# Modulated causal attention, then six windowed-attention and gated feed-forward layers

A Trainium2 kernel in raw Bass, and a series of changes to it. Each change is traced through the code, then its result is given.

The kernel runs causal attention over eight batch entries, then six layers of windowed attention and a gated feed-forward block, and adds a gated residual at the end. Work is recorded in one `Queue` per engine: each signalled instruction raises that engine's semaphore by one and returns a token, and a later instruction names the tokens it must wait for. DMAs are issued from SP and count in sixteens on a `Slot`. Two contexts in `C`, one for even and one for odd batch entries, hold their own SBUF buffers and a ring of four PSUM banks, and `together` records their generators step by step in turn. Each `Place` carries a `free` list of the tokens that must have passed before it may be overwritten.

## The inputs

The reference program's inputs, by name, type and shape:

~~~text
L0_attn_x: float32 [8, 512, 128]
L0_attn_Wq: float32 [128, 1024]
L0_attn_Wk: float32 [128, 1024]
L0_attn_Wv: float32 [128, 1024]
L0_attn_Wo: float32 [1024, 128]
L0_attn_bo: float32 [128]
L0_ffn_Wqkv: float32 [6, 128, 3072]
L0_ffn_q_scale: float32 [6, 64]
L0_ffn_k_scale: float32 [6, 64]
L0_ffn_Wo: float32 [6, 1024, 128]
L0_ffn_ln_g: float32 [6, 128]
L0_ffn_ln_b: float32 [6, 128]
L0_ffn_W1: float32 [6, 128, 682]
L0_ffn_b1: float32 [6, 682]
L0_ffn_W2: float32 [6, 341, 128]
L0_ffn_b2: float32 [6, 128]
L0_c: float32 [8, 128]
L0_wmod: float32 [128, 768]
~~~

## The kernel

This version passes the check below.

~~~python
from contextlib import ExitStack
import numpy as np
import concourse.bass as bass
from concourse import mybir
F32 = mybir.dt.float32
BF16 = mybir.dt.bfloat16
ALU = mybir.AluOpType
ACT = mybir.ActivationFunctionType
AXX = mybir.AxisListType.X
NB = 8
S = 512
D = 128
NH = 16
DH = 64
L = 6
W = 32
NT = S // 128
FF = 341
FP = [128, 128, FF - 256]
NEG = -1e30
LN2 = 0.6931471805599453
V_BO, V_LAYER, V_B1 = 0, 1, 5
V_COLS = 1 + L * 10
class Queue:
    def __init__(self, name, sem):
        self.name, self.sem, self.count, self.items, self.waited = name, sem, 0, [], {}
    def wait(self, *tokens):
        need = {}
        for t in tokens:
            if t is not None and t[1] > need.get(t[0], (None, 0))[1]:
                need[t[0]] = t
        for key, t in need.items():
            if self.waited.get(key, 0) < t[1]:
                self.waited[key] = t[1]
                self.items.append(("wait", t[2], t[1]))
    def do(self, fn, *tokens, signal=True):
        self.wait(*tokens)
        if signal:
            self.count += 1
            self.items.append(("do", fn, self.sem, 1))
            return (self.name, self.count, self.sem)
        self.items.append(("do", fn, None, 0))
        return None
    def dma(self, slot, out, in_, *tokens):
        self.wait(*tokens)
        slot.count += 16
        self.items.append(("do", lambda e: e.dma_start(out, in_), slot.sem, 16))
        return (slot.name, slot.count, slot.sem)
    def play(self, eng):
        for it in self.items:
            if it[0] == "wait":
                eng.wait_ge(it[1], it[2])
            else:
                ins = it[1](eng)
                if it[2] is not None:
                    ins.then_inc(it[2], it[3])
class Slot:
    def __init__(self, name, sem):
        self.name, self.sem, self.count = name, sem, 0
class Place:
    def __init__(self, ap):
        self.ap, self.free = ap, []
class Ring:
    def __init__(self, places):
        self.places, self.at = places, 0
    def take(self):
        p = self.places[self.at % len(self.places)]
        self.at += 1
        return p
def constants():
    f = np.float32
    pos = np.arange(S)
    half = np.arange(0, DH, 2, dtype=f)
    inv = (f(1.0) / np.power(f(10000.0), half / f(DH))).astype(f)
    freqs = (pos.astype(f)[:, None] * inv[None, :]).astype(f).astype(np.float64)
    base = ((half + f(0.4 * DH)) / f(1.4 * DH)).astype(f).astype(np.float64)
    scale = base[None, :] ** ((pos - S // 2) / (W // 2))[:, None]
    cos, sin = np.cos(freqs), np.sin(freqs)
    rows = []
    for s in (8.0 * scale, 1.0 / scale):
        rows.append((np.concatenate([cos * s, cos * s], -1), np.concatenate([-sin * s, sin * s], -1)))
    tab = np.zeros((2, 128, NT, 2, DH), f)
    for qk in range(2):
        for cs in range(2):
            tab[cs, :, :, qk, :] = rows[qk][cs].reshape(NT, 128, DH).transpose(1, 0, 2)
    p = np.arange(128)[:, None]
    r = np.arange(64)[None, :]
    pw = p % W
    ok = np.where(r < W, pw <= r, (r - W) <= pw)
    first = ok & ~((p < W) & (r < W))
    mp = np.where(ok, 0.0, NEG)
    mp0 = np.where(first, 0.0, NEG)
    maskp = np.stack([np.concatenate([np.tile(mp0, (1, 4)), np.tile(mp, (1, 4))], 1), np.tile(mp, (1, 8))], 1)
    j = np.arange(128)[:, None]
    i = np.arange(160)[None, :]
    maskt = np.tile(np.where((j <= i) & (i <= j + W), 0.0, NEG), (1, 2))
    q = np.arange(128)[:, None]
    k = np.arange(128)[None, :]
    maskaq = np.where(k <= q, 0.0, NEG)
    maskak = np.where(k >= q, 0.0, NEG)
    masks = np.concatenate([maskp.reshape(128, 1024), maskt, maskaq, maskak, np.eye(128)], 1).astype(f)
    sel = np.repeat(np.eye(8), 128, 1).astype(f)
    mats = np.concatenate([np.eye(128), np.eye(128) - 1.0 / 128, np.full((128, 128), 1.0 / 128)], 1).astype(f)
    return {"tab": tab.reshape(2, 128, NT * 2 * DH), "masks": masks, "sel": sel, "mats": mats}
def program(nc, xt, wqt, wkt, wv, wo, wqkv, wof, w1, w2, vecs, scl, ct, wmod, tab, masks, sel, mats, out):
    ctx = ExitStack()
    with ctx:
        def sb(name, shape, dt=F32):
            return ctx.enter_context(nc.sbuf_tensor(name, shape, dt))
        def sem(name):
            return ctx.enter_context(nc.semaphore(name))
        PE = Queue("pe", sem("s_pe"))
        AC = Queue("act", sem("s_act"))
        DV = Queue("dve", sem("s_dve"))
        GP = Queue("pool", sem("s_pool"))
        SP = Queue("sync", None)
        def slot(name):
            return Slot(name, sem("s_" + name))
        t_mats = sb("t_mats", [128, 384])
        ident, center, mean = t_mats[:, 0:128], t_mats[:, 128:256], t_mats[:, 256:384]
        t_masks = sb("t_masks", [128, 1024 + 320 + 384], BF16)
        maskp = [t_masks[:, 512 * n:512 * n + 512] for n in range(2)]
        maskt = t_masks[:, 1024:1344]
        maskaq, maskak, identb = (t_masks[:, 1344 + 128 * n:1472 + 128 * n] for n in range(3))
        t_sel = sb("t_sel", [8, 8 * 128], BF16)
        t_tab = [sb(f"t_tab{n}", [128, NT, 2, DH]) for n in range(2)]
        t_rot = [sb(f"t_rot{n}", [128, NT, 2, DH]) for n in range(2)]
        t_scl = sb("t_scl", [128, 2, DH])
        t_vec = sb("t_vec", [128, V_COLS])
        t_mod = sb("t_mod", [128, 6, NB])
        t_ct = sb("t_ct", [128, 3, NB])
        xb = sb("xb", [128, NB, S + 1])
        xn = sb("xn", [128, NB, S])
        wbig = sb("wbig", [128, 3 * 1024])
        wout = sb("wout", [128, 8, 128])
        w1r = sb("w1r", [128, 2 * FF])
        w2r = sb("w2r", [128, 3, 128])
        b1s = sb("b1s", [128, 6])
        class Ctx:
            pass
        C = []
        for n in range(2):
            c = Ctx()
            c.qt = [Place(sb(f"qt{n}{x}", [128, 4, W + S])) for x in "qk"]
            c.qh = [Place(sb(f"qh{n}{x}", [128, 4, W + S], BF16)) for x in "qk"]
            c.v = Place(sb(f"v{n}", [128, NT, 8, 65]))
            c.pt = Ring([Place(sb(f"pt{n}{i}", [128, 8 * 160])) for i in range(2)])
            c.wk = Ring([Place(sb(f"wk{n}{i}", [128, 512])) for i in range(6)])
            c.ot = Place(sb(f"ot{n}", [128, 4, S]))
            c.acc = Place(sb(f"acc{n}", [128, S]))
            c.ngm = Place(sb(f"ngm{n}", [8, S + W], BF16))
            c.sm = Ring([Place(sb(f"sm{n}{i}", [128, 32])) for i in range(12)])
            c.ps = Ring([Place(ctx.enter_context(nc.psum_tensor(f"ps{n}{i}", [128, 512], F32))) for i in range(4)])
            C.append(c)
        def mm(o, l, r, *tokens, start=True, stop=True, signal=False, **kw):
            return PE.do(lambda e: e.matmul(o, l, r, start=start, stop=stop, skip_group_check=True, **kw),
                         *tokens, signal=signal)
        def tr(o, i, idn, *tokens, signal=False):
            return PE.do(lambda e: e.transpose(o, i, idn), *tokens, signal=signal)
        def act(o, i, f, *tokens, **kw):
            return AC.do(lambda e: e.activation(o, i, f, **kw), *tokens)
        def tt(q, o, a, b, op, *tokens):
            return q.do(lambda e: e.tensor_tensor(o, a, b, op), *tokens)
        def ts(q, o, a, s1, s2, o0, o1, *tokens):
            if o1 is None:
                return q.do(lambda e: e.tensor_scalar(o, a, s1, None, o0), *tokens)
            return q.do(lambda e: e.tensor_scalar(o, a, s1, s2, o0, o1), *tokens)
        def copy(q, o, i, *tokens):
            return q.do(lambda e: e.tensor_copy(o, i), *tokens)
        def reduce(o, i, op, *tokens):
            return DV.do(lambda e: e.tensor_reduce(o, i, AXX, op), *tokens)
        def recip(o, i, *tokens):
            return DV.do(lambda e: e.reciprocal(o, i), *tokens)
        def fill(o, value, *tokens):
            return DV.do(lambda e: e.memset(o, value), *tokens)
        def stt(o, a, s, b, o0, o1, *tokens):
            return DV.do(lambda e: e.scalar_tensor_tensor(out=o, in0=a, scalar=s, in1=b, op0=o0, op1=o1), *tokens)
        s_c = slot("const")
        st_masks = C[0].qt[0].ap.rearrange("p a b -> p (a b)")[:, 0:1728]
        st_sel = C[1].qt[0].ap.rearrange("p a b -> p (a b)")[0:8, 0:1024]
        for o, i in ((t_mats[:, :], mats), (st_masks, masks), (st_sel, sel),
                     (t_tab[0][:, :, :, :].rearrange("p a b c -> p (a b c)"), tab[0]),
                     (t_tab[1][:, :, :, :].rearrange("p a b c -> p (a b c)"), tab[1]),
                     (t_vec[:, :], vecs), (t_ct[:, 0, :], ct)):
            const_in = SP.dma(s_c, o, i)
        s_x = slot("x")
        for b in range(NB):
            x_in = SP.dma(s_x, xb[:, b, 0:S], xt[b])
        s_wa = slot("wa")
        wqk_in = SP.dma(s_wa, wbig[:, 0:1024].rearrange("p (a c) -> p a c", a=8), wqt.rearrange("(a p) c -> p a c", p=128))
        wqk_in = SP.dma(s_wa, wbig[:, 1024:2048].rearrange("p (a c) -> p a c", a=8), wkt.rearrange("(a p) c -> p a c", p=128))
        wqk_in = wv_in = SP.dma(s_wa, wbig[:, 2048:3072], wv)
        s_wo = slot("wo")
        wo_in = SP.dma(s_wo, wout[:, :, :], wo.rearrange("(a p) c -> p a c", p=128))
        s_wm = slot("wm")
        wmod_t = xn[:, 0, :]
        wm_in = SP.dma(s_wm, xn[:, 0:2, 0:384], wmod.rearrange("p (a c) -> p a c", a=2))
        pads = [copy(DV, t_masks[:, :], st_masks, const_in), copy(DV, t_sel[:, :], st_sel)]
        t_eps = sb("t_eps", [128, 2])
        pads.append(fill(t_eps[:, 0:1], 1e-5, *pads))
        pads.append(fill(t_eps[:, 1:2], 10.0 * LN2))
        for c in C:
            for k in range(2):
                for t in (c.qt[k].ap, c.qh[k].ap):
                    pads.append(fill(t[:, :, S:S + W] if k == 0 else t[:, :, 0:W], 0.0))
            pads.append(fill(c.ngm.ap[:, S:S + W], 0.0))
            pads.append(fill(c.v.ap[:, :, :, 64:65], 1.0))
        ready = pads[-1]
        def tables(name):
            AC.do(lambda e: e.preload_act_table_set(name), signal=False)
        tables("natural_log_exp_and_others")
        ex = act(t_ct[:, 1, :], t_ct[:, 0, :], ACT.Exp, const_in, ready, scale=-1.0)
        a1 = ts(DV, t_ct[:, 1, :], t_ct[:, 1, :], 1.0, None, ALU.add, None, ex)
        a1 = recip(t_ct[:, 2, :], t_ct[:, 1, :], a1)
        silu = tt(DV, t_ct[:, 1, :], t_ct[:, 0, :], t_ct[:, 2, :], ALU.mult, a1)
        bank = C[0].ps.take()
        for j in range(6):
            pm = mm(bank.ap[:, 8 * j:8 * j + 8], xn[:, j // 3, 128 * (j % 3):128 * (j % 3) + 128], t_ct[:, 1, :],
                    silu, wm_in, start=(j == 0), stop=(j == 5), signal=True)
        mod = copy(DV, t_mod[:, :, :].rearrange("p a b -> p (a b)"), bank.ap[:, 0:48], pm)
        bank.free = [mod]
        for j in (1, 4):
            mod = ts(DV, t_mod[:, j, :], t_mod[:, j, :], 1.0, None, ALU.add, None, mod)
        for j in (2, 5):
            g = t_mod[:, j, :]
            m1 = ts(DV, t_ct[:, 0, :], g, 0.0, None, ALU.is_ge, None, mod)
            m1 = ts(DV, t_ct[:, 0, :], t_ct[:, 0, :], 2.0, -1.0, ALU.mult, ALU.add, m1)
            m2 = ts(DV, t_ct[:, 2, :], g, -1.0, None, ALU.mult, None, m1)
            m2 = tt(DV, t_ct[:, 2, :], t_ct[:, 2, :], g, ALU.max, m2)
            m2 = ts(DV, t_ct[:, 2, :], t_ct[:, 2, :], 0.25, None, ALU.max, None, m2)
            mod = tt(DV, g, t_ct[:, 0, :], t_ct[:, 2, :], ALU.mult, m2)
        mods = mod
        pm_wm = pm
        afold = xn[:, 4:8, :].rearrange("p a b -> p (a b)")
        fold = []
        for g in range(4):
            bank_e, bank_o = C[g % 2].ps.take(), C[g % 2].ps.take()
            for r in range(4):
                h = 4 * g + r
                bk = (bank_e, bank_o)[h % 2]
                rows = slice(64 * (h % 2), 64 * (h % 2) + 64)
                pm = mm(bk.ap[:, 128 * (r // 2):128 * (r // 2) + 128],
                        wbig[rows, 128 * (h // 2):128 * (h // 2) + 128],
                        wbig[rows, 1024 + 128 * (h // 2):1152 + 128 * (h // 2)], wqk_in, *bk.free,
                        signal=True)
            dst = afold[:, 512 * g:512 * g + 512].rearrange("p (a e c) -> p a e c", a=2, e=2)
            for e_, bk in enumerate((bank_e, bank_o)):
                f = act(dst[:, :, e_, :], bk.ap[:, 0:256].rearrange("p (a c) -> p a c", a=2), ACT.Copy, pm, scale=0.125)
                bk.free = [f]
            fold.append(f)
        fold = fold[-1]
        x_ready = {b: x_in for b in range(NB)}
        x_read = {b: [] for b in range(NB)}
        def rsqrt(c, src, dst, tmp, shift, *tokens):
            sc, bi = (2.0 ** 20, t_eps[:, 1:2]) if shift else (1.0, 0.0)
            a = act(tmp, src, ACT.Ln, *tokens, scale=sc)
            a = act(dst, tmp, ACT.Exp, a, scale=-0.5, bias=bi)
            d = tt(DV, tmp, dst, dst, ALU.mult, a)
            d = tt(DV, tmp, tmp, src, ALU.mult, d)
            d = ts(DV, tmp, tmp, -0.5, 1.5, ALU.mult, ALU.add, d)
            return tt(DV, dst, dst, tmp, ALU.mult, d)
        def layernorm(c, src, dst, t_src, *dst_free):
            pc, pv = c.ps.take(), c.ps.take()
            ctr = mm(pc.ap[:, :], center, src, t_src, *pc.free, signal=True)
            wq, wr, wt = c.wk.take(), c.wk.take(), c.wk.take()
            sq = act(wq.ap[:, :], pc.ap[:, :], ACT.Square, ctr, *wq.free)
            var = mm(pv.ap[:, :], mean, wq.ap[:, :], sq, *pv.free, signal=True)
            v = ts(DV, wr.ap[:, :], pv.ap[:, :], 1e-5, None, ALU.add, None, var, *wr.free)
            pv.free = [v]
            r = rsqrt(c, wr.ap[:, :], wq.ap[:, :], wt.ap[:, :], False, v, *wt.free)
            done = tt(DV, dst, pc.ap[:, :], wq.ap[:, :], ALU.mult, r, *dst_free)
            pc.free, wq.free, wr.free, wt.free = [done, sq], [done], [done], [done]
            return done, ctr
        def finish_heads(c, half, o_place, t, o_done):
            bank = c.ps.take()
            for i in range(4):
                p = tr(bank.ap[:, 128 * i:128 * i + 128], o_place.ap[:, 128 * i:128 * i + 128], ident,
                       o_done, *bank.free, signal=(i == 3))
            o_place.free = [p]
            e = act(c.ot.ap[:, :, 128 * t:128 * t + 128], bank.ap[:, :].rearrange("p (a b) -> p a b", a=4), ACT.Copy,
                    p, *c.ot.free)
            bank.free = [e]
            return e
        def project_out(c, b, half, ot_done, w_in, emit):
            bank = c.ps.take()
            for i in range(4):
                p = mm(bank.ap[:, :], wout[:, 4 * half + i, :], c.ot.ap[:, i, :], ot_done, w_in, *bank.free,
                       start=(i == 0), stop=(i == 3), signal=(i == 3))
            c.ot.free = [p]
            if half == 0:
                a = act(c.acc.ap[:, :], bank.ap[:, :], ACT.Copy, p, *c.acc.free)
                bank.free = [a]
                c.acc_done = a
                return p
            s = tt(DV, c.acc.ap[:, :], bank.ap[:, :], c.acc.ap[:, :], ALU.add, p, c.acc_done)
            bank.free = [s]
            c.acc.free = [emit(s)]
            return p
        def v_chunk(c, src, t, wcols, t_src, w_in):
            bank = c.ps.take()
            p = mm(bank.ap[:, :], src[:, 128 * t:128 * t + 128], wbig[:, wcols:wcols + 512], t_src, w_in, *bank.free,
                   signal=True)
            v = act(c.v.ap[:, t, :, 0:64], bank.ap[:, :].rearrange("p (h d) -> p h d", h=8), ACT.Copy,
                    p, ready, *c.v.free)
            bank.free = [v]
            return p, v
        def causal(c, b):
            ht, hh = c.qt[1].ap[:, 0, 0:S], c.qh[1].ap[:, 0, 0:S]
            done, read = layernorm(c, xb[:, b, 0:S], ht, x_ready[b], *c.qt[1].free, *c.qh[1].free)
            hdone = ts(DV, ht, ht, t_mod[:, 1, b:b + 1], t_mod[:, 0, b:b + 1], ALU.mult, ALU.add, done, mods)
            hcast = copy(DV, hh, ht, hdone)
            yield
            last = None
            for half in range(2):
                for t in range(NT):
                    p, v_done = v_chunk(c, ht, t, 2048 + 512 * half, hdone, wv_in)
                c.v.free = []
                yield
                o_half = c.obig
                for g in range(2):
                    yt, yh = c.qt[0].ap, c.qh[0].ap
                    for r in range(4):
                        h = 8 * half + 4 * g + r
                        bank = c.ps.take()
                        p = mm(bank.ap[:, :], afold[:, 128 * h:128 * h + 128], ht, hdone, fold, *bank.free, signal=True)
                        y1 = act(yt[:, r, 0:S], bank.ap[:, :], ACT.Copy, p, *c.qt[0].free)
                        y2 = copy(DV, yh[:, r, 0:S], yt[:, r, 0:S], y1, *c.qh[0].free)
                        bank.free = [y1]
                    c.qt[0].free, c.qh[0].free = [], []
                    yield
                    m = c.sm.take()
                    for i in range(NT):
                        for r in range(4):
                            bank = c.ps.take()
                            n = 128 * (i + 1)
                            mm(bank.ap[:, 0:n], yh[:, r, 128 * i:128 * i + 128], hh[:, 0:n], y2, hcast, *bank.free,
                               start=True, stop=False)
                            p = mm(bank.ap[:, n - 128:n], identb, maskaq, start=False, stop=True, signal=True)
                            mx = reduce(m.ap[:, 4 * i + r:4 * i + r + 1], bank.ap[:, 0:n], ALU.max, p, *m.free)
                            bank.free = [mx]
                        yield
                    c.qh[0].free = [p]
                    bank = c.ps.take()
                    for i in range(NT):
                        p = tr(bank.ap[0:4, 128 * i:128 * i + 128], m.ap[:, 4 * i:4 * i + 4], ident, mx, *bank.free,
                               signal=(i == NT - 1))
                    m.free = [p]
                    ng = act(c.ngm.ap[0:4, 0:S], bank.ap[0:4, :], ACT.Copy, p, *c.ngm.free, scale=-1.0)
                    bank.free = [ng]
                    yield
                    for r in range(4):
                        h8 = 4 * g + r
                        pt = c.pt.take()
                        off = 0
                        offs = []
                        for j in range(NT):
                            n = S - 128 * j
                            bank = c.ps.take()
                            mm(bank.ap[:, 0:n], ht[:, 128 * j:128 * j + 128], yt[:, r, 128 * j:S], y1, hdone,
                               *bank.free, start=True, stop=False)
                            mm(bank.ap[:, 0:n], t_sel[0:4, 128 * r:128 * r + 128], c.ngm.ap[0:4, 128 * j:S], ng,
                               start=False, stop=False)
                            p = mm(bank.ap[:, 0:128], identb, maskak, start=False, stop=True, signal=True)
                            ex = act(pt.ap[:, off:off + n], bank.ap[:, 0:n], ACT.Exp, p, *pt.free)
                            bank.free = [ex]
                            offs.append(off)
                            off += n
                        yield
                        bank = c.ps.take()
                        first = True
                        for i in range(NT):
                            for j in range(i + 1):
                                at = offs[j] + 128 * (i - j)
                                p = mm(bank.ap[:, 65 * i:65 * i + 65], pt.ap[:, at:at + 128], c.v.ap[:, j, h8, :],
                                       ex, v_done, *bank.free, start=first, stop=(i == NT - 1 and j == i),
                                       signal=(i == NT - 1 and j == i))
                                first = False
                        pt.free = [p]
                        rc = c.sm.take()
                        pv = bank.ap[:, 0:260].rearrange("p (a b) -> p a b", a=4)
                        d = recip(rc.ap[:, 0:4], pv[:, :, 64], p, *rc.free)
                        o = tt(DV, o_half.ap[:, :, 64 * r:64 * r + 64], pv[:, :, 0:64],
                               rc.ap[:, 0:4].unsqueeze(2).to_broadcast([128, 4, 64]), ALU.mult, d, *o_half.free, mods, pm_wm)
                        rc.free = [o]
                        bank.free = [o]
                        yield
                    c.qt[0].free = [p]
                    c.ngm.free = [p]
                    c.v.free = [p]
                    for tp in range(2):
                        bank = c.ps.take()
                        for y in range(4):
                            t, i = 2 * tp + y // 2, y % 2
                            p = tr(bank.ap[:, 128 * y:128 * y + 128], o_half.ap[:, t, 128 * i:128 * i + 128], ident, o,
                                   *bank.free, signal=(y == 3))
                        e = act(c.ot.ap[:, 2 * g:2 * g + 2, 256 * tp:256 * tp + 256].rearrange(
                            "p a (t n) -> p t a n", t=2), bank.ap[:, :].rearrange("p (t a n) -> p t a n", t=2, a=2),
                            ACT.Copy, p, *c.ot.free)
                        bank.free = [e]
                    o_half.free = [p]
                c.ot.free = []
                yield
                def emit(s):
                    z = ts(DV, c.acc.ap[:, :], c.acc.ap[:, :], t_vec[:, V_BO:V_BO + 1], t_mod[:, 2, b:b + 1],
                           ALU.add, ALU.mult, s)
                    z = tt(DV, xb[:, b, 0:S], xb[:, b, 0:S], c.acc.ap[:, :], ALU.add, z, read)
                    c.x1 = z
                    return z
                last = project_out(c, b, half, e, wo_in, emit)
                yield
            c.qt[1].free, c.qh[1].free = [last], [last]
            x1 = c.x1
            wp = c.wk.take()
            keep = SP.dma(s_x1[b], x1d[b], xb[:, b, 0:S], x1)
            done, read = layernorm(c, xb[:, b, 0:S], wp.ap[:, :], x1, *wp.free)
            z = fill(xb[64:128, b, 0:1], 0.0, read, keep)
            a = ts(DV, xb[0:64, b, 0:S], wp.ap[0:64, :], t_mod[0:64, 4, b:b + 1], t_mod[0:64, 3, b:b + 1],
                   ALU.mult, ALU.add, done, keep)
            a2 = ts(DV, xb[64:128, b, 1:S + 1], wp.ap[64:128, :], t_mod[64:128, 4, b:b + 1],
                    t_mod[64:128, 3, b:b + 1], ALU.mult, ALU.add, done, z)
            wp.free = [a2]
            x_ready[b] = a2
            kept[b] = keep
            yield
        def local(c, b, li):
            src = xb[:, b, :]
            xt_ = x_ready[b]
            for half in range(2):
                for k in range(2):
                    col = 1024 * k + 512 * half
                    for t in range(NT):
                        bank = c.ps.take()
                        p = mm(bank.ap[:, :], src[:, 128 * t:128 * t + 128], wbig[:, col:col + 512], xt_, c.w_in,
                               *bank.free, signal=True)
                        wn, wu, ww = c.wk.take(), c.wk.take(), c.wk.take()
                        s1, s2, s3 = c.sm.take(), c.sm.take(), c.sm.take()
                        sq = act(ww.ap[:, :], bank.ap[:, :], ACT.Square, p, *ww.free)
                        ss = reduce(s1.ap[:, 0:8], ww.ap[:, :].rearrange("p (h d) -> p h d", h=8), ALU.add, sq, *s1.free)
                        ss = ts(DV, s1.ap[:, 0:8], s1.ap[:, 0:8], 1e-24, None, ALU.max, None, ss)
                        rn = rsqrt(c, s1.ap[:, 0:8], s2.ap[:, 0:8], s3.ap[:, 0:8], True, ss, *s2.free, *s3.free)
                        q3 = lambda a: a.rearrange("p (h d) -> p h d", h=8)
                        n = tt(DV, q3(wn.ap[:, :]), q3(bank.ap[:, :]),
                               s2.ap[:, 0:8].unsqueeze(2).to_broadcast([128, 8, 64]), ALU.mult, rn, *wn.free)
                        bank.free = [n, sq]
                        for s_ in (s1, s2, s3):
                            s_.free = [n]
                        u = tt(DV, q3(wu.ap[:, :]), q3(wn.ap[:, :]),
                               t_rot[0][:, t, k, :].unsqueeze(1).to_broadcast([128, 8, 64]), ALU.mult,
                               n, c.rot, *wu.free)
                        q4 = lambda a: a.rearrange("p (h e d) -> p h e d", h=8, e=2)
                        v = n
                        for e_ in range(2):
                            v = tt(GP, q4(ww.ap[:, :])[:, :, e_, :], q4(wn.ap[:, :])[:, :, 1 - e_, :],
                                   t_rot[1][:, t, k, 32 * e_:32 * e_ + 32].unsqueeze(1).to_broadcast([128, 8, 32]),
                                   ALU.mult, v, ss, c.rot, n)
                        w_ = tt(GP, wu.ap[:, :], wu.ap[:, :], ww.ap[:, :], ALU.add, v, u)
                        wn.free, ww.free = [u, v], [w_]
                        yield
                        bank = c.ps.take()
                        for i in range(4):
                            p = tr(bank.ap[:, 128 * i:128 * i + 128], wu.ap[:, 128 * i:128 * i + 128], ident, w_,
                                   *bank.free, signal=(i == 3))
                        wu.free = [p]
                        o = W if k else 0
                        b3 = bank.ap[:, :].rearrange("p (a b) -> p a b", a=4)
                        e1 = act(c.qt[k].ap[:, :, o + 128 * t:o + 128 * t + 128], b3, ACT.Copy, p, ready, *c.qt[k].free)
                        e2 = copy(DV, c.qh[k].ap[:, :, o + 128 * t:o + 128 * t + 128],
                                  c.qt[k].ap[:, :, o + 128 * t:o + 128 * t + 128], e1, ready, *c.qh[k].free)
                        bank.free = [e1]
                    c.qt[k].free, c.qh[k].free = [], []
                qk32, qk16 = e1, e2
                for t in range(NT):
                    p, v_done = v_chunk(c, src, t, 2048 + 512 * half, xt_, c.w_in)
                c.v.free = []
                x_read[b] = [p]
                yield
                m = c.sm.take()
                for tp in range(2):
                    be, bo = c.ps.take(), c.ps.take()
                    for bk in (be, bo):
                        mm(bk.ap[:, :], identb, maskp[tp], *bk.free, start=True, stop=False)
                    for tq in range(2):
                        t = 2 * tp + tq
                        for i in range(4):
                            for e_, bk in enumerate((be, bo)):
                                rows = slice(64 * e_, 64 * e_ + 64)
                                for g in range(4):
                                    o = 256 * tq + 64 * i
                                    last = tq == 1 and i == 3 and g == 3
                                    p = mm(bk.ap[32 * g:32 * g + 32, o:o + 64],
                                           c.qh[0].ap[rows, i, 128 * t + 32 * g:128 * t + 32 * g + 32],
                                           c.qh[1].ap[rows, i, 128 * t + 32 * g:128 * t + 32 * g + 64], qk16,
                                           start=False, stop=last, signal=last,
                                           tile_position=(64 * e_, 32 * g))
                    for e_, bk in enumerate((be, bo)):
                        mx = reduce(m.ap[:, 16 * tp:16 * tp + 16].rearrange("p (t e i) -> p t e i", t=2, e=2)[:, :, e_, :],
                                    bk.ap[:, :].rearrange("p (t i r) -> p t i r", t=2, i=4), ALU.max, p, *m.free)
                        bk.free = [mx]
                    yield
                c.qh[0].free, c.qh[1].free = [p], [p]
                bank = c.ps.take()
                for t in range(NT):
                    p = tr(bank.ap[0:8, 128 * t:128 * t + 128], m.ap[:, 8 * t:8 * t + 8], ident, mx, *bank.free,
                           signal=(t == NT - 1))
                m.free = [p]
                ng = act(c.ngm.ap[:, 0:S], bank.ap[0:8, :], ACT.Copy, p, *c.ngm.free, scale=-1.0)
                bank.free = [ng]
                yield
                prev = None
                for t in range(NT):
                    pt = c.pt.take()
                    exps = {}
                    for pair in range(2):
                        banks = (c.ps.take(), c.ps.take())
                        for bk in banks:
                            mm(bk.ap[:, 0:320], identb, maskt, *bk.free, start=True, stop=False)
                        for e_, bk in enumerate(banks):
                            for y in range(2):
                                r = 4 * e_ + 2 * pair + y
                                mm(bk.ap[:, 160 * y:160 * y + 160], t_sel[0:8, 128 * r:128 * r + 128],
                                   c.ngm.ap[:, 128 * t:128 * t + 160], ng, start=False, stop=False)
                        for y in range(2):
                            for e_, bk in enumerate(banks):
                                rows = slice(64 * e_, 64 * e_ + 64)
                                i = 2 * pair + y
                                p = mm(bk.ap[:, 160 * y:160 * y + 160],
                                       c.qt[1].ap[rows, i, W + 128 * t:W + 128 * t + 128],
                                       c.qt[0].ap[rows, i, 128 * t:128 * t + 160], qk32,
                                       start=False, stop=(y == 1), signal=(y == 1))
                        for e_, bk in enumerate(banks):
                            r = 4 * e_ + 2 * pair
                            ex = act(pt.ap[:, 160 * r:160 * r + 320], bk.ap[:, 0:320], ACT.Exp, p, *pt.free)
                            bk.free = [ex]
                        yield
                    banks = (c.ps.take(), c.ps.take())
                    for e_, bk in enumerate(banks):
                        for i in range(4):
                            r = 4 * e_ + i
                            h8 = 2 * i + e_
                            p = mm(bk.ap[:, 65 * i:65 * i + 65], pt.ap[:, 160 * r:160 * r + 128],
                                   c.v.ap[:, t, h8, :], ex, v_done, *bk.free, start=(i == 0),
                                   stop=(i == 3), signal=(i == 3))
                    if prev is not None:
                        for e_, bk in enumerate(banks):
                            for i in range(4):
                                r = 4 * e_ + i
                                h8 = 2 * i + e_
                                p = mm(bk.ap[0:32, 65 * i:65 * i + 65],
                                       prev.ap[96:128, 160 * r + 128:160 * r + 160], c.v.ap[96:128, t - 1, h8, :],
                                       start=False, stop=(i == 3), signal=(i == 3), tile_position=(96, 0))
                        prev.free = [p]
                    prev = pt
                    wo_ = c.wk.take()
                    for e_, bk in enumerate(banks):
                        rc = c.sm.take()
                        pv = bk.ap[:, 0:260].rearrange("p (a b) -> p a b", a=4)
                        d = recip(rc.ap[:, 0:4], pv[:, :, 64], p, *rc.free)
                        o = tt(DV, wo_.ap[:, :].rearrange("p (i e d) -> p i e d", i=4, e=2)[:, :, e_, :], pv[:, :, 0:64],
                               rc.ap[:, 0:4].unsqueeze(2).to_broadcast([128, 4, 64]), ALU.mult, d, *wo_.free)
                        rc.free = [o]
                        bk.free = [o]
                    yield
                    e = finish_heads(c, half, wo_, t, o)
                prev.free = [p]
                c.qt[0].free, c.qt[1].free, c.ngm.free, c.v.free = [p], [p], [p], [p]
                c.ot.free = []
                def emit(s):
                    a = tt(DV, xb[0:64, b, 0:S], xb[0:64, b, 0:S], c.acc.ap[0:64, :], ALU.add, s, xt_, *x_read[b])
                    a = tt(DV, xb[64:128, b, 1:S + 1], xb[64:128, b, 1:S + 1], c.acc.ap[64:128, :], ALU.add, s)
                    c.x1 = a
                    return a
                last = project_out(c, b, half, e, c.wo_in, emit)
                wo_read.append(last)
                yield
            done, read = layernorm(c, xb[:, b, 0:S], xn[:, b, :], c.x1, *xn_free[b])
            x_ready[b], x_read[b] = c.x1, [read]
            xn_ready[b] = done
            yield
        def feed(c, b, li):
            us = []
            for j in range(3):
                n = FP[j]
                ba, bg = c.ps.take(), c.ps.take()
                mm(ba.ap[0:n, :], w1r[:, 128 * j:128 * j + n], xn[:, b, :], xn_ready[b], c.w1_in, *ba.free)
                p = mm(bg.ap[0:n, :], w1r[:, FF + 128 * j:FF + 128 * j + n], xn[:, b, :], *bg.free, signal=True)
                g, u = c.wk.take(), c.wk.take()
                ge = act(g.ap[0:n, :], bg.ap[0:n, :], ACT.Gelu, p, c.b1_in, *g.free, bias=b1s[0:n, 3 + j:4 + j])
                ud = stt(u.ap[0:n, :], ba.ap[0:n, :], b1s[0:n, j:j + 1], g.ap[0:n, :], ALU.add, ALU.mult, ge, *u.free)
                bg.free, ba.free, g.free = [ge], [ud], [ud]
                us.append((u, ud))
                yield
            xn_free[b] = [p]
            bank = c.ps.take()
            for j in range(3):
                n = FP[j]
                p = mm(bank.ap[:, :], w2r[0:n, j, :], us[j][0].ap[0:n, :], us[j][1], c.w2_in, *bank.free,
                       start=(j == 0), stop=(j == 2), signal=(j == 2))
                us[j][0].free = [p]
            us[0][0].free = us[1][0].free = us[2][0].free = [p]
            w2_read.append(p)
            b2 = t_vec[:, V_LAYER + 10 * li + 2:V_LAYER + 10 * li + 3]
            a = stt(xb[0:64, b, 0:S], bank.ap[0:64, :], b2[0:64, :], xb[0:64, b, 0:S], ALU.add, ALU.add, p,
                    x_ready[b], *x_read[b])
            a = stt(xb[64:128, b, 1:S + 1], bank.ap[64:128, :], b2[64:128, :], xb[64:128, b, 1:S + 1],
                    ALU.add, ALU.add, p)
            bank.free = [a]
            x_ready[b] = a
            x_read[b] = []
            yield
        def together(works):
            live = [(lambda ws: (y for w in ws for y in w))(ws) for ws in works]
            step = 0
            while live:
                for g in list(live):
                    try:
                        next(g)
                    except StopIteration:
                        live.remove(g)
        s_x1 = [slot(f"x1_{b}") for b in range(NB)]
        x1d = nc.dram_tensor("x1_keep", [NB, 128, S], F32).ap()
        kept = {}
        xn_free = {b: [] for b in range(NB)}
        xn_ready = {}
        for n, c in enumerate(C):
            c.n = n
            c.obig = Place(xn[:, 2 * n:2 * n + 2, :].rearrange("p a (b d) -> p (a b) d", b=2))
        together([[causal(C[n], b) for b in range(n, NB, 2)] for n in range(2)])
        fold_read = [PE_last for PE_last in [(PE.name, PE.count, PE.sem)]]
        for b in range(NB):
            xn_free[b] = list(fold_read)
        s_w1, s_w2, s_scl = slot("w1"), slot("w2"), slot("scl")
        wo_read, w2_read = [], []
        rot = None
        b1d = None
        for li in range(L):
            big_free = fold_read if li == 0 else qkv_read
            w_in = SP.dma(s_wa, wbig[:, :], wqkv[li], *big_free)
            wo_in2 = SP.dma(s_wo, wout[:, :, :], wof[li].rearrange("(a p) c -> p a c", p=128), *big_free)
            scl_in = SP.dma(s_scl, t_scl[:, :, :].rearrange("p a b -> p (a b)"), scl[li], rot)
            w1_in = SP.dma(s_w1, w1r[:, :], w1[li], *w2_read, b1d)
            for j in range(3):
                w2_in = SP.dma(s_w2, w2r[0:FP[j], j, :], w2[li, 128 * j:128 * j + FP[j], :], *w2_read)
            r1 = tt(GP, t_rot[0][:, :, :, :], t_tab[0][:, :, :, :],
                    t_scl[:, :, :].unsqueeze(1).to_broadcast([128, NT, 2, DH]), ALU.mult, scl_in, const_in, *big_free)
            for e_ in range(2):
                rot = tt(GP, t_rot[1][:, :, :, 32 * e_:32 * e_ + 32], t_tab[1][:, :, :, 32 * e_:32 * e_ + 32],
                         t_scl[:, :, 32 * (1 - e_):32 * (1 - e_) + 32].unsqueeze(1).to_broadcast([128, NT, 2, 32]),
                         ALU.mult, r1)
            bank = C[0].ps.take()
            vl = V_LAYER + 10 * li
            for k in range(2):
                for j in range(3):
                    n = FP[j]
                    pb = mm(bank.ap[0:n, 3 * k + j:3 * k + j + 1], w1r[:, FF * k + 128 * j:FF * k + 128 * j + n],
                            t_vec[:, vl + 1:vl + 2], w1_in, *bank.free, start=(k == 0 and j == 0), stop=True,
                            signal=True)
            for k in range(2):
                tt(DV, b1s[:, 3 * k:3 * k + 2], bank.ap[:, 3 * k:3 * k + 2], t_vec[:, vl + 4 + 3 * k:vl + 6 + 3 * k],
                   ALU.add, pb, *w2_read)
                b1d = tt(DV, b1s[0:FP[2], 3 * k + 2:3 * k + 3], bank.ap[0:FP[2], 3 * k + 2:3 * k + 3],
                         t_vec[0:FP[2], vl + 6 + 3 * k:vl + 7 + 3 * k], ALU.add)
            bank.free = [b1d]
            w1s = ts(DV, w1r[:, :], w1r[:, :], t_vec[:, vl:vl + 1], None, ALU.mult, None, b1d)
            for c in C:
                c.w_in, c.wo_in, c.rot, c.w1_in, c.b1_in, c.w2_in = w_in, wo_in2, rot, w1s, b1d, w2_in
            wo_read.clear()
            tables("natural_log_exp_and_others")
            together([[local(C[n], b, li) for b in range(n, NB, 2)] for n in range(2)])
            tables("gelu_and_others")
            qkv_read = [(PE.name, PE.count, PE.sem), (GP.name, GP.count, GP.sem), (DV.name, DV.count, DV.sem)]
            w2_read.clear()
            together([[feed(C[n], b, li) for b in range(n, NB, 2)] for n in range(2)])
            b1d = w2_read[-1]
        s_out, s_x1r = slot("out"), slot("x1r")
        for b in range(NB):
            back = SP.dma(s_x1r, xn[:, b, :], x1d[b], kept[b], *xn_free[b])
        for b in range(NB):
            z = stt(xn[0:64, b, :], xb[0:64, b, 0:S], t_mod[0:64, 5, b:b + 1], xn[0:64, b, :], ALU.mult, ALU.add,
                    back, x_ready[b])
            z = stt(xn[64:128, b, :], xb[64:128, b, 1:S + 1], t_mod[64:128, 5, b:b + 1], xn[64:128, b, :],
                    ALU.mult, ALU.add)
            o = SP.dma(s_out, out[b], xn[:, b, :], z)
        SP.wait(o)
        block = ctx.enter_context(nc.Block())
        @block.sync
        def _(e):
            SP.play(e)
        @block.tensor
        def _(e):
            PE.play(e)
        @block.scalar
        def _(e):
            AC.play(e)
        @block.vector
        def _(e):
            DV.play(e)
        @block.gpsimd
        def _(e):
            GP.play(e)
def kernel(**inputs):
    import concourse.bacc as _bacc
    from concourse.bass_utils import run_bass_kernel_spmd as _run
    a = {k: np.asarray(v) for k, v in inputs.items()}
    f = np.float32
    vecs = np.zeros((128, V_COLS), f)
    vecs[:, V_BO] = a["L0_attn_bo"]
    for li in range(L):
        o = V_LAYER + 10 * li
        vecs[:, o] = a["L0_ffn_ln_g"][li]
        vecs[:, o + 1] = a["L0_ffn_ln_b"][li]
        vecs[:, o + 2] = a["L0_ffn_b2"][li]
        for k in range(2):
            for j in range(3):
                vecs[0:FP[j], o + 4 + 3 * k + j] = a["L0_ffn_b1"][li][FF * k + 128 * j:FF * k + 128 * j + FP[j]]
    scl = np.concatenate([a["L0_ffn_q_scale"], a["L0_ffn_k_scale"]], 1)
    arrays = {
        "xt": a["L0_attn_x"].transpose(0, 2, 1),
        "wqt": a["L0_attn_Wq"].T, "wkt": a["L0_attn_Wk"].T, "wv": a["L0_attn_Wv"], "wo": a["L0_attn_Wo"],
        "wqkv": a["L0_ffn_Wqkv"], "wof": a["L0_ffn_Wo"], "w1": a["L0_ffn_W1"], "w2": a["L0_ffn_W2"],
        "vecs": vecs, "scl": np.broadcast_to(scl[:, None, :], (L, 128, 2 * DH)), "ct": a["L0_c"].T, "wmod": a["L0_wmod"],
    }
    arrays.update(constants())
    arrays = {k: np.ascontiguousarray(v) for k, v in arrays.items()}
    nc = _bacc.Bacc("TRN2", target_bir_lowering=False, num_devices=1)
    args = {k: nc.dram_tensor(k, v.shape, mybir.dt.from_np(v.dtype), kind="ExternalInput").ap() for k, v in arrays.items()}
    args["out"] = nc.dram_tensor("out", (NB, 128, S), F32, kind="ExternalOutput").ap()
    program(nc, **args)
    r = _run(nc, [arrays], core_ids=[0])
    return r.results[0]["out"].transpose(0, 2, 1)
~~~

## The check

Each version is built for the chip and then run in the instruction-level simulator with its race detector on. The run must end, and the outputs must be finite and agree with the reference within bounds. A version can fail by a data race (a PSUM bank conflict among them), a semaphore race, a deadlock, NaN or inf, wrong values, a read of memory that it has not written, or a refusal by the build. The simulator fills memory that was never written with NaN and refuses most reads of bytes that still belong to an earlier tile.

## Change 1, to the kernel above

This one passes the check and is taken as given; some later changes start from it.

~~~diff
--- before.py
+++ after.py
@@ -664,9 +664,7 @@
             for c in C:
                 c.w_in, c.wo_in, c.rot, c.w1_in, c.b1_in, c.w2_in = w_in, wo_in2, rot, w1s, b1d, w2_in
             wo_read.clear()
-            tables("natural_log_exp_and_others")
             together([[local(C[n], b, li) for b in range(n, NB, 2)] for n in range(2)])
-            tables("gelu_and_others")
             qkv_read = [(PE.name, PE.count, PE.sem), (GP.name, GP.count, GP.sem), (DV.name, DV.count, DV.sem)]
             w2_read.clear()
             together([[feed(C[n], b, li) for b in range(n, NB, 2)] for n in range(2)])
~~~

## Change 2, on top of change 1

~~~diff
--- before.py
+++ after.py
@@ -83,6 +83,8 @@
     for qk in range(2):
         for cs in range(2):
             tab[cs, :, :, qk, :] = rows[qk][cs].reshape(NT, 128, DH).transpose(1, 0, 2)
+    import ml_dtypes
+    bf = ml_dtypes.bfloat16
     p = np.arange(128)[:, None]
     r = np.arange(64)[None, :]
     pw = p % W
@@ -98,8 +100,8 @@
     k = np.arange(128)[None, :]
     maskaq = np.where(k <= q, 0.0, NEG)
     maskak = np.where(k >= q, 0.0, NEG)
-    masks = np.concatenate([maskp.reshape(128, 1024), maskt, maskaq, maskak, np.eye(128)], 1).astype(f)
-    sel = np.repeat(np.eye(8), 128, 1).astype(f)
+    masks = np.concatenate([maskp.reshape(128, 1024), maskt, maskaq, maskak, np.eye(128)], 1).astype(bf)
+    sel = np.repeat(np.eye(8), 128, 1).astype(bf)
     mats = np.concatenate([np.eye(128), np.eye(128) - 1.0 / 128, np.full((128, 128), 1.0 / 128)], 1).astype(f)
     return {"tab": tab.reshape(2, 128, NT * 2 * DH), "masks": masks, "sel": sel, "mats": mats}
 def program(nc, xt, wqt, wkt, wv, wo, wqkv, wof, w1, w2, vecs, scl, ct, wmod, tab, masks, sel, mats, out):
@@ -176,9 +178,7 @@
         def stt(o, a, s, b, o0, o1, *tokens):
             return DV.do(lambda e: e.scalar_tensor_tensor(out=o, in0=a, scalar=s, in1=b, op0=o0, op1=o1), *tokens)
         s_c = slot("const")
-        st_masks = C[0].qt[0].ap.rearrange("p a b -> p (a b)")[:, 0:1728]
-        st_sel = C[1].qt[0].ap.rearrange("p a b -> p (a b)")[0:8, 0:1024]
-        for o, i in ((t_mats[:, :], mats), (st_masks, masks), (st_sel, sel),
+        for o, i in ((t_mats[:, :], mats), (t_masks[:, :], masks), (t_sel[:, :], sel),
                      (t_tab[0][:, :, :, :].rearrange("p a b c -> p (a b c)"), tab[0]),
                      (t_tab[1][:, :, :, :].rearrange("p a b c -> p (a b c)"), tab[1]),
                      (t_vec[:, :], vecs), (t_ct[:, 0, :], ct)):
@@ -189,15 +189,15 @@
         s_wa = slot("wa")
         wqk_in = SP.dma(s_wa, wbig[:, 0:1024].rearrange("p (a c) -> p a c", a=8), wqt.rearrange("(a p) c -> p a c", p=128))
         wqk_in = SP.dma(s_wa, wbig[:, 1024:2048].rearrange("p (a c) -> p a c", a=8), wkt.rearrange("(a p) c -> p a c", p=128))
-        wqk_in = wv_in = SP.dma(s_wa, wbig[:, 2048:3072], wv)
+        wv_in = SP.dma(s_wa, wbig[:, 2048:3072], wv)
         s_wo = slot("wo")
         wo_in = SP.dma(s_wo, wout[:, :, :], wo.rearrange("(a p) c -> p a c", p=128))
         s_wm = slot("wm")
         wmod_t = xn[:, 0, :]
         wm_in = SP.dma(s_wm, xn[:, 0:2, 0:384], wmod.rearrange("p (a c) -> p a c", a=2))
-        pads = [copy(DV, t_masks[:, :], st_masks, const_in), copy(DV, t_sel[:, :], st_sel)]
+        pads = []
         t_eps = sb("t_eps", [128, 2])
-        pads.append(fill(t_eps[:, 0:1], 1e-5, *pads))
+        pads.append(fill(t_eps[:, 0:1], 1e-5))
         pads.append(fill(t_eps[:, 1:2], 10.0 * LN2))
         for c in C:
             for k in range(2):
@@ -206,9 +206,6 @@
             pads.append(fill(c.ngm.ap[:, S:S + W], 0.0))
             pads.append(fill(c.v.ap[:, :, :, 64:65], 1.0))
         ready = pads[-1]
-        def tables(name):
-            AC.do(lambda e: e.preload_act_table_set(name), signal=False)
-        tables("natural_log_exp_and_others")
         ex = act(t_ct[:, 1, :], t_ct[:, 0, :], ACT.Exp, const_in, ready, scale=-1.0)
         a1 = ts(DV, t_ct[:, 1, :], t_ct[:, 1, :], 1.0, None, ALU.add, None, ex)
         a1 = recip(t_ct[:, 2, :], t_ct[:, 1, :], a1)
@@ -411,7 +408,7 @@
             c.qt[1].free, c.qh[1].free = [last], [last]
             x1 = c.x1
             wp = c.wk.take()
-            keep = SP.dma(s_x1[b], x1d[b], xb[:, b, 0:S], x1)
+            keep = SP.dma(s_x1, x1d[b], xb[:, b, 0:S], x1)
             done, read = layernorm(c, xb[:, b, 0:S], wp.ap[:, :], x1, *wp.free)
             z = fill(xb[64:128, b, 0:1], 0.0, read, keep)
             a = ts(DV, xb[0:64, b, 0:S], wp.ap[0:64, :], t_mod[0:64, 4, b:b + 1], t_mod[0:64, 3, b:b + 1],
@@ -616,7 +613,7 @@
                         next(g)
                     except StopIteration:
                         live.remove(g)
-        s_x1 = [slot(f"x1_{b}") for b in range(NB)]
+        s_x1 = slot("x1")
         x1d = nc.dram_tensor("x1_keep", [NB, 128, S], F32).ap()
         kept = {}
         xn_free = {b: [] for b in range(NB)}
~~~

The change loads `masks` and `sel` as bfloat16 straight into `t_masks` and `t_sel`, drops the remaining table preload, gives `wqk_in` its own count, and puts all `x1d` stores on one `s_x1`. Two things are to be checked: whether `s_wa` at the count in `wqk_in` proves both earlier loads landed, and whether each `keep` count on `s_x1` proves its own store finished.

Three loads bring `s_wa` to 16, 32 and 48, and `wqk_in` now holds 32. Before the fold matmuls the PE queue has already waited for `wm_in`, queued on SP behind all three. That load spans 128 partitions, so all 16 DMA engines post its increments. The Trainium skill, "DMA: Bandwidth & Descriptors", says such an increment lands only after every earlier write of its engine. All three weight loads have landed by then, so this place holds.

On the single `s_x1`, `keep` is 16 for batch 0 and 32 for batch 1. `together` alternates the contexts, so both half-1 `project_out` calls put their `emit` additions on the DVE queue ahead of batch 0's `fill(xb[64:128, b, 0:1], 0.0, read, keep)`. SP waits only for `x1` before each store, so both stores can be in flight when the DVE waits for 16. Fifteen increments of one store and one of the other meet that wait. The memset may then overwrite a column that batch 0's store is still reading.

Verdict: it fails with a semaphore race.

Result: the version failed with a semaphore race.

~~~text
SemaphoreRace: DVE (I-57310) waits for semaphore $109 s_x1 >= 16, which can be met by SP (I-73) (incremented it to 16) and also by SP (I-75) (incremented it to 32): on hardware the wait may pass after either.
~~~

## Change 3, on top of change 1

~~~diff
--- before.py
+++ after.py
@@ -83,6 +83,8 @@
     for qk in range(2):
         for cs in range(2):
             tab[cs, :, :, qk, :] = rows[qk][cs].reshape(NT, 128, DH).transpose(1, 0, 2)
+    import ml_dtypes
+    bf = ml_dtypes.bfloat16
     p = np.arange(128)[:, None]
     r = np.arange(64)[None, :]
     pw = p % W
@@ -98,8 +100,8 @@
     k = np.arange(128)[None, :]
     maskaq = np.where(k <= q, 0.0, NEG)
     maskak = np.where(k >= q, 0.0, NEG)
-    masks = np.concatenate([maskp.reshape(128, 1024), maskt, maskaq, maskak, np.eye(128)], 1).astype(f)
-    sel = np.repeat(np.eye(8), 128, 1).astype(f)
+    masks = np.concatenate([maskp.reshape(128, 1024), maskt, maskaq, maskak, np.eye(128)], 1).astype(bf)
+    sel = np.repeat(np.eye(8), 128, 1).astype(bf)
     mats = np.concatenate([np.eye(128), np.eye(128) - 1.0 / 128, np.full((128, 128), 1.0 / 128)], 1).astype(f)
     return {"tab": tab.reshape(2, 128, NT * 2 * DH), "masks": masks, "sel": sel, "mats": mats}
 def program(nc, xt, wqt, wkt, wv, wo, wqkv, wof, w1, w2, vecs, scl, ct, wmod, tab, masks, sel, mats, out):
@@ -176,9 +178,7 @@
         def stt(o, a, s, b, o0, o1, *tokens):
             return DV.do(lambda e: e.scalar_tensor_tensor(out=o, in0=a, scalar=s, in1=b, op0=o0, op1=o1), *tokens)
         s_c = slot("const")
-        st_masks = C[0].qt[0].ap.rearrange("p a b -> p (a b)")[:, 0:1728]
-        st_sel = C[1].qt[0].ap.rearrange("p a b -> p (a b)")[0:8, 0:1024]
-        for o, i in ((t_mats[:, :], mats), (st_masks, masks), (st_sel, sel),
+        for o, i in ((t_mats[:, :], mats), (t_masks[:, :], masks), (t_sel[:, :], sel),
                      (t_tab[0][:, :, :, :].rearrange("p a b c -> p (a b c)"), tab[0]),
                      (t_tab[1][:, :, :, :].rearrange("p a b c -> p (a b c)"), tab[1]),
                      (t_vec[:, :], vecs), (t_ct[:, 0, :], ct)):
@@ -189,15 +189,15 @@
         s_wa = slot("wa")
         wqk_in = SP.dma(s_wa, wbig[:, 0:1024].rearrange("p (a c) -> p a c", a=8), wqt.rearrange("(a p) c -> p a c", p=128))
         wqk_in = SP.dma(s_wa, wbig[:, 1024:2048].rearrange("p (a c) -> p a c", a=8), wkt.rearrange("(a p) c -> p a c", p=128))
-        wqk_in = wv_in = SP.dma(s_wa, wbig[:, 2048:3072], wv)
+        wv_in = SP.dma(s_wa, wbig[:, 2048:3072], wv)
         s_wo = slot("wo")
         wo_in = SP.dma(s_wo, wout[:, :, :], wo.rearrange("(a p) c -> p a c", p=128))
         s_wm = slot("wm")
         wmod_t = xn[:, 0, :]
         wm_in = SP.dma(s_wm, xn[:, 0:2, 0:384], wmod.rearrange("p (a c) -> p a c", a=2))
-        pads = [copy(DV, t_masks[:, :], st_masks, const_in), copy(DV, t_sel[:, :], st_sel)]
+        pads = []
         t_eps = sb("t_eps", [128, 2])
-        pads.append(fill(t_eps[:, 0:1], 1e-5, *pads))
+        pads.append(fill(t_eps[:, 0:1], 1e-5))
         pads.append(fill(t_eps[:, 1:2], 10.0 * LN2))
         for c in C:
             for k in range(2):
@@ -206,9 +206,6 @@
             pads.append(fill(c.ngm.ap[:, S:S + W], 0.0))
             pads.append(fill(c.v.ap[:, :, :, 64:65], 1.0))
         ready = pads[-1]
-        def tables(name):
-            AC.do(lambda e: e.preload_act_table_set(name), signal=False)
-        tables("natural_log_exp_and_others")
         ex = act(t_ct[:, 1, :], t_ct[:, 0, :], ACT.Exp, const_in, ready, scale=-1.0)
         a1 = ts(DV, t_ct[:, 1, :], t_ct[:, 1, :], 1.0, None, ALU.add, None, ex)
         a1 = recip(t_ct[:, 2, :], t_ct[:, 1, :], a1)
@@ -324,8 +321,8 @@
                         bank = c.ps.take()
                         p = mm(bank.ap[:, :], afold[:, 128 * h:128 * h + 128], ht, hdone, fold, *bank.free, signal=True)
                         y1 = act(yt[:, r, 0:S], bank.ap[:, :], ACT.Copy, p, *c.qt[0].free)
-                        y2 = copy(DV, yh[:, r, 0:S], yt[:, r, 0:S], y1, *c.qh[0].free)
-                        bank.free = [y1]
+                        y2 = copy(DV, yh[:, r, 0:S], bank.ap[:, :], p, *c.qh[0].free)
+                        bank.free = [y1, y2]
                     c.qt[0].free, c.qh[0].free = [], []
                     yield
                     m = c.sm.take()
@@ -411,7 +408,7 @@
             c.qt[1].free, c.qh[1].free = [last], [last]
             x1 = c.x1
             wp = c.wk.take()
-            keep = SP.dma(s_x1[b], x1d[b], xb[:, b, 0:S], x1)
+            keep = SP.dma(s_x1, x1d[b], xb[:, b, 0:S], x1)
             done, read = layernorm(c, xb[:, b, 0:S], wp.ap[:, :], x1, *wp.free)
             z = fill(xb[64:128, b, 0:1], 0.0, read, keep)
             a = ts(DV, xb[0:64, b, 0:S], wp.ap[0:64, :], t_mod[0:64, 4, b:b + 1], t_mod[0:64, 3, b:b + 1],
@@ -616,7 +613,7 @@
                         next(g)
                     except StopIteration:
                         live.remove(g)
-        s_x1 = [slot(f"x1_{b}") for b in range(NB)]
+        s_x1 = slot("x1")
         x1d = nc.dram_tensor("x1_keep", [NB, 128, S], F32).ap()
         kept = {}
         xn_free = {b: [] for b in range(NB)}
~~~

The change loads bfloat16 masks directly, drops the table preload, separates `wqk_in` from `wv_in`, shares one `s_x1`, and makes the `yh` copy read PSUM instead of `yt`. Two things are to be checked: whether each intermediate count waited for on `s_wa` and `s_x1` proves that the intended transfers landed, and whether `y1` and `y2` may both read `bank` with no order between them.

`wqk_in` holds 32 of the 48 that three loads add to `s_wa`. PE waits first for `wm_in`, queued behind them; its 128-partition load makes all 16 DMA engines post, each after its earlier writes, so 32 suffices. On the shared `s_x1`, `keep` is 16 for batch 0 and 32 for batch 1, and both stores can be in flight at the wait for 16, so mixed increments can meet it. That fault sits in `fill` after both halves of `causal`; the loop over `r` in half 0 comes earlier.

There `bank` is `[128, 512]` float32, 2048 bytes per partition: one PSUM bank across all quadrants. `y1` reads it on Activation and `y2` on DVE. At the first `r`, `c.qt[0].free` and `c.qh[0].free` are empty, so each waits for `p` alone. `bank.free = [y1, y2]` holds back only a later matmul. The Trainium skill, "PSUM — Partial Sum Buffer", says two engines on one bank and quadrant collide, reads against reads included. Both reads start on the same signal, unordered.

Verdict: it fails with a data race.

Result: the version failed with a data race.

~~~text
PsumBankConflict: PSUM bank conflict (core 0): Activation READ(ps03) and the earlier DVE READ(ps03) both use PSUM bank 3, partitions 0-31, and nothing orders them: the earlier instruction is DVE instruction #49 and engine Activation is only synchronized with DVE instructions through #47. Two engines may not access one 2048-byte PSUM bank within the same 32-partition quadrant at the same time, reads included and whether or not their bytes overlap (here partitions 0-127 on DVE and 0-127 on Activation): the bank is one single-ported RAM per partition and the hardware does not arbitrate. On trn2 the NEFF runs to completion and NRT reports TRAINIUM_NC_ERROR_TYPE_PSUM_COLLISION (NRT_EXEC_COMPLETED_WITH_ERR, code 1004), a colliding read can return corrupted data and a colliding Activation or DVE write is mostly dropped; measured for every pairing of a PE write, an Activation read or write and a DVE read or write in one block, clean across quadrants and across banks. Order the two with a semaphore wait, or put them on different banks. (neuron-cc's scheduler fences such pairs, in a pass concourse does not run; Tile serializes the accesses to each PSUM bank.)
[cut]
~~~

## Change 4, on top of change 1

~~~diff
--- before.py
+++ after.py
@@ -83,6 +83,8 @@
     for qk in range(2):
         for cs in range(2):
             tab[cs, :, :, qk, :] = rows[qk][cs].reshape(NT, 128, DH).transpose(1, 0, 2)
+    import ml_dtypes
+    bf = ml_dtypes.bfloat16
     p = np.arange(128)[:, None]
     r = np.arange(64)[None, :]
     pw = p % W
@@ -98,8 +100,8 @@
     k = np.arange(128)[None, :]
     maskaq = np.where(k <= q, 0.0, NEG)
     maskak = np.where(k >= q, 0.0, NEG)
-    masks = np.concatenate([maskp.reshape(128, 1024), maskt, maskaq, maskak, np.eye(128)], 1).astype(f)
-    sel = np.repeat(np.eye(8), 128, 1).astype(f)
+    masks = np.concatenate([maskp.reshape(128, 1024), maskt, maskaq, maskak, np.eye(128)], 1).astype(bf)
+    sel = np.repeat(np.eye(8), 128, 1).astype(bf)
     mats = np.concatenate([np.eye(128), np.eye(128) - 1.0 / 128, np.full((128, 128), 1.0 / 128)], 1).astype(f)
     return {"tab": tab.reshape(2, 128, NT * 2 * DH), "masks": masks, "sel": sel, "mats": mats}
 def program(nc, xt, wqt, wkt, wv, wo, wqkv, wof, w1, w2, vecs, scl, ct, wmod, tab, masks, sel, mats, out):
@@ -176,9 +178,7 @@
         def stt(o, a, s, b, o0, o1, *tokens):
             return DV.do(lambda e: e.scalar_tensor_tensor(out=o, in0=a, scalar=s, in1=b, op0=o0, op1=o1), *tokens)
         s_c = slot("const")
-        st_masks = C[0].qt[0].ap.rearrange("p a b -> p (a b)")[:, 0:1728]
-        st_sel = C[1].qt[0].ap.rearrange("p a b -> p (a b)")[0:8, 0:1024]
-        for o, i in ((t_mats[:, :], mats), (st_masks, masks), (st_sel, sel),
+        for o, i in ((t_mats[:, :], mats), (t_masks[:, :], masks), (t_sel[:, :], sel),
                      (t_tab[0][:, :, :, :].rearrange("p a b c -> p (a b c)"), tab[0]),
                      (t_tab[1][:, :, :, :].rearrange("p a b c -> p (a b c)"), tab[1]),
                      (t_vec[:, :], vecs), (t_ct[:, 0, :], ct)):
@@ -195,9 +195,9 @@
         s_wm = slot("wm")
         wmod_t = xn[:, 0, :]
         wm_in = SP.dma(s_wm, xn[:, 0:2, 0:384], wmod.rearrange("p (a c) -> p a c", a=2))
-        pads = [copy(DV, t_masks[:, :], st_masks, const_in), copy(DV, t_sel[:, :], st_sel)]
+        pads = []
         t_eps = sb("t_eps", [128, 2])
-        pads.append(fill(t_eps[:, 0:1], 1e-5, *pads))
+        pads.append(fill(t_eps[:, 0:1], 1e-5))
         pads.append(fill(t_eps[:, 1:2], 10.0 * LN2))
         for c in C:
             for k in range(2):
~~~

The change builds `masks` and `sel` in bfloat16 on the host and loads them straight into `t_masks` and `t_sel`, removing the float32 staging, the two copies and their wait on `const_in`. Two things are to be checked: whether every reader of `t_masks` and `t_sel` is still ordered behind `const_in`, and whether the DRAM arrays match those buffers in dtype and column layout.

Seven loads on `s_c` add 7 × 16 = 112, and `const_in` holds 112, the full total, so reaching it needs every increment of every load. `ex` on `AC` waits for `const_in`. The DVE addition waits for `ex`, the reciprocal and `silu` follow by token, and the first PE matmul waits for `silu`. The readers of `t_masks` and `t_sel` are the matmuls that use `identb`, `maskaq`, `maskak`, `maskp`, `maskt` and `t_sel`, all later on that PE queue. Each of them stands behind `const_in`.

The host arrays end in `.astype(bf)`, and `mybir.dt.from_np(v.dtype)` gives the DRAM tensors that dtype; both buffers are `BF16`, so the SP load casts nothing. The columns are 1024 + 320 + 128 + 128 + 128 = 1728 in the order `maskp`, `maskt`, `maskaq`, `maskak`, identity, which match the slices at 0, 1024, 1344, 1472 and 1600. `sel` is `[8, 1024]`, as is `t_sel`. The pad fills touch `qt`, which these loads no longer use.

Verdict: it passes the check.

Result: the version passed the check.

## Change 5, on top of change 4

~~~diff
--- before.py
+++ after.py
@@ -178,7 +178,9 @@
         def stt(o, a, s, b, o0, o1, *tokens):
             return DV.do(lambda e: e.scalar_tensor_tensor(out=o, in0=a, scalar=s, in1=b, op0=o0, op1=o1), *tokens)
         s_c = slot("const")
-        for o, i in ((t_mats[:, :], mats), (t_masks[:, :], masks), (t_sel[:, :], sel),
+        st_masks = C[0].qt[0].ap.rearrange("p a b -> p (a b)")[:, 0:1728]
+        st_sel = C[1].qt[0].ap.rearrange("p a b -> p (a b)")[0:8, 0:1024]
+        for o, i in ((t_mats[:, :], mats), (st_masks, masks), (st_sel, sel),
                      (t_tab[0][:, :, :, :].rearrange("p a b c -> p (a b c)"), tab[0]),
                      (t_tab[1][:, :, :, :].rearrange("p a b c -> p (a b c)"), tab[1]),
                      (t_vec[:, :], vecs), (t_ct[:, 0, :], ct)):
@@ -206,9 +208,6 @@
             pads.append(fill(c.ngm.ap[:, S:S + W], 0.0))
             pads.append(fill(c.v.ap[:, :, :, 64:65], 1.0))
         ready = pads[-1]
-        def tables(name):
-            AC.do(lambda e: e.preload_act_table_set(name), signal=False)
-        tables("natural_log_exp_and_others")
         ex = act(t_ct[:, 1, :], t_ct[:, 0, :], ACT.Exp, const_in, ready, scale=-1.0)
         a1 = ts(DV, t_ct[:, 1, :], t_ct[:, 1, :], 1.0, None, ALU.add, None, ex)
         a1 = recip(t_ct[:, 2, :], t_ct[:, 1, :], a1)
~~~

The change points the loads of the bfloat16 `masks` and `sel` at the views `st_masks` and `st_sel` of the `qt` buffers, and removes the remaining table preload. Two things are to be checked: whether `t_masks` and `t_sel` are written before the matmuls read them, and whether `SP.dma` may move `masks` and `sel` into views of that dtype.

In the version it starts from, `pads = []` stands where copies into the mask buffers once stood, and `t_masks` and `t_sel` were filled by the loads on `s_c` alone. Those loads now target `st_masks` and `st_sel`. The matmuls still read `identb`, `maskaq`, `maskak`, `maskp`, `maskt` and `t_sel`, so they would read bytes that were never written. That fault shows only when the program is run.

`constants` returns `masks` and `sel` with `.astype(bf)`, and `from_np` makes their DRAM tensors bfloat16. `qt` is made by `sb(f"qt{n}{x}", [128, 4, W + S])` with the default `dt=F32`, and `rearrange` keeps the dtype, so `st_masks` is a float32 view of 1728 columns. `SP.dma` turns this into `e.dma_start(out, in_)` on the sync engine. Source and destination dtypes differ, which is a cast, and a DMA that casts may be issued only from GpSimd, a rule enforced at build time. `play` emits the float32 `mats` load first and meets the cast at the second item, before anything runs.

Verdict: the build refuses it.

Result: the version was refused by the build.

~~~text
ValueError: only gpsimd can initiate dmas that cast (dtypes that differ, or float32r to float32r), but attempted to cast in_=AP(tensor=DRamTensorHandle(name='masks', shape=VecI64([128, 1728]), dtype=dt.bfloat16, base_partition=0, manual_sbuf_range=None, manual_base_name=None, donated_from=None), offset=0, ap=[[1728, 128], [1, 1728]], const_val=None, runtime_checks=(), dep_tracking_offset=None) to out=AP(tensor=SBTensorHandle(name='qt0q', shape=VecI64([128, 4, 544]), dtype=dt.float32, base_partition=0, manual_sbuf_range=None, manual_base_name=None, donated_from=None), offset=0, ap=[[2176, 128], [1, 1728]], const_val=None, runtime_checks=(), dep_tracking_offset=None)
  line 682, in program: @block.sync
  line 684, in _: SP.play(e)
  line 54, in play: ins = it[1](eng)
[cut]
~~~

## Change 6, on top of change 4

~~~diff
--- before.py
+++ after.py
@@ -189,7 +189,7 @@
         s_wa = slot("wa")
         wqk_in = SP.dma(s_wa, wbig[:, 0:1024].rearrange("p (a c) -> p a c", a=8), wqt.rearrange("(a p) c -> p a c", p=128))
         wqk_in = SP.dma(s_wa, wbig[:, 1024:2048].rearrange("p (a c) -> p a c", a=8), wkt.rearrange("(a p) c -> p a c", p=128))
-        wqk_in = wv_in = SP.dma(s_wa, wbig[:, 2048:3072], wv)
+        wv_in = SP.dma(s_wa, wbig[:, 2048:3072], wv)
         s_wo = slot("wo")
         wo_in = SP.dma(s_wo, wout[:, :, :], wo.rearrange("(a p) c -> p a c", p=128))
         s_wm = slot("wm")
@@ -206,9 +206,6 @@
             pads.append(fill(c.ngm.ap[:, S:S + W], 0.0))
             pads.append(fill(c.v.ap[:, :, :, 64:65], 1.0))
         ready = pads[-1]
-        def tables(name):
-            AC.do(lambda e: e.preload_act_table_set(name), signal=False)
-        tables("natural_log_exp_and_others")
         ex = act(t_ct[:, 1, :], t_ct[:, 0, :], ACT.Exp, const_in, ready, scale=-1.0)
         a1 = ts(DV, t_ct[:, 1, :], t_ct[:, 1, :], 1.0, None, ALU.add, None, ex)
         a1 = recip(t_ct[:, 2, :], t_ct[:, 1, :], a1)
~~~

The change gives `wqk_in` the count of the second load on `s_wa`, leaving `wv_in` the third, and removes the remaining activation table preload. Two things are to be checked: whether the first `Exp` and later activations have their table sets loaded without `tables`, and whether `s_wa` reaching the `wqk_in` count proves that both `wqt` and `wkt` are in `wbig` before the fold matmuls.

The version it starts from calls `tables` only once, directly below its definition, so removing both leaves no caller. The item carried `signal=False` and no tokens, so the count on `AC` does not move. The build places a table load before each activation that needs one, and this covers the first `Exp`, the later `Ln` and `Exp`, and each `Gelu`.

The loads of `wqt`, `wkt` and `wv` bring `s_wa` to 16, 32 and 48. A wait for 32 alone could be met by a mix that includes increments of `wv`. The PE queue, however, first plays the six modulation matmuls, which wait for `wm_in`, 16 on `s_wm`. That load is queued on SP after all three and spans 128 partitions on both sides, so all 16 DMA engines post its increments. Each increment is a strongly ordered write that lands after every earlier write of its engine. When PE reaches the fold matmuls, `wqt`, `wkt` and `wv` are all in `wbig` and `s_wa` stands at 48. In `causal`, `v_chunk` waits for `wv_in`, the full 48.

Verdict: it passes the check.

Result: the version passed the check.
